# A change to a kernel

A Trainium2 kernel in raw Bass. Each change is traced through the code before it is run; then its result is given, and at the end why.

## The inputs

From the reference program:

~~~python
kernel_name = 'mk_xattn_seq_d4_seqx_r8_592f67'
~~~

The reference program's inputs, by name, type and shape:

~~~text
x: float32 [32, 64, 256]
ctx_2048: float32 [32, 64, 256]
mask_BxS2_ik0: int32 [32, 64]
mask_BxS2_bf1: bool [32, 64]
L0_xattn_ln1_scale: float32 [256]
L0_xattn_ln1_offset: float32 [256]
L0_xattn_wq1: float32 [256, 2048]
L0_xattn_bq1: float32 [2048]
L0_xattn_wk1: float32 [256, 2048]
L0_xattn_bk1: float32 [2048]
L0_xattn_wv1: float32 [256, 2048]
L0_xattn_bv1: float32 [2048]
L0_xattn_wo1: float32 [2048, 256]
L0_xattn_bo1: float32 [256]
L0_xattn_bias_k1: float32 [1, 1, 16, 128]
L0_xattn_bias_v1: float32 [1, 1, 16, 128]
L0_xattn_ln2_scale: float32 [256]
L0_xattn_ln2_offset: float32 [256]
L0_xattn_wq2: float32 [256, 2048]
L0_xattn_bq2: float32 [2048]
L0_xattn_wk2: float32 [256, 2048]
L0_xattn_bk2: float32 [2048]
L0_xattn_wv2: float32 [256, 2048]
L0_xattn_bv2: float32 [2048]
L0_xattn_wo2: float32 [2048, 256]
L0_xattn_bo2: float32 [256]
L0_xattn_bias_k2: float32 [1, 1, 16, 128]
L0_xattn_bias_v2: float32 [1, 1, 16, 128]
L0_xattn_ln_mlp_scale: float32 [256]
L0_xattn_ln_mlp_offset: float32 [256]
L0_xattn_w_fc1: float32 [256, 1024]
L0_xattn_b_fc1: float32 [1024]
L0_xattn_w_fc2: float32 [1024, 256]
L0_xattn_b_fc2: float32 [256]
L1_xattn_q_w: float32 [256, 256]
L1_xattn_q_b: float32 [256]
L1_xattn_kv_w: float32 [256, 512]
L1_xattn_kv_b: float32 [512]
L1_xattn_out_w: float32 [256, 256]
L1_xattn_out_b: float32 [256]
L1_xattn_postnorm_w: float32 [256]
L1_xattn_mlp_w1: float32 [256, 1024]
L1_xattn_mlp_b1: float32 [1024]
L1_xattn_mlp_w2: float32 [1024, 256]
L1_xattn_mlp_b2: float32 [256]
L2_xattn_ln1_w: float32 [256]
L2_xattn_ln1_b: float32 [256]
L2_xattn_q_w: float32 [256, 256]
L2_xattn_q_b: float32 [256]
L2_xattn_k_w: float32 [256, 256]
L2_xattn_k_b: float32 [256]
L2_xattn_v_w: float32 [256, 256]
L2_xattn_v_b: float32 [256]
L2_xattn_cproj_w: float32 [256, 256]
L2_xattn_cproj_b: float32 [256]
L2_xattn_ln2_w: float32 [256]
L2_xattn_ln2_b: float32 [256]
L2_xattn_fc_w: float32 [256, 1024]
L2_xattn_fc_b: float32 [1024]
L2_xattn_proj_w: float32 [1024, 256]
L2_xattn_proj_b: float32 [256]
L3_xattn_Wg: float32 [32, 64]
L3_xattn_bg: float32 [32]
L3_xattn_Wtheta: float32 [32, 64]
L3_xattn_btheta: float32 [32]
L3_xattn_Wphi: float32 [32, 64]
L3_xattn_bphi: float32 [32]
L3_xattn_Wz: float32 [64, 32]
L3_xattn_bz: float32 [64]
L3_xattn_gamma: float32 [64]
L3_xattn_beta: float32 [64]
~~~

## The kernel

This version passes the check below. Parts that the changes do not touch are left out, as marked.

~~~python
import math
from contextlib import ExitStack
import numpy as np
import concourse.bass as bass
from concourse import mybir
from concourse.alu_op_type import AluOpType as ALU
F32 = mybir.dt.float32
F32R = mybir.dt.float32r
I32 = mybir.dt.int32
U8 = mybir.dt.uint8
BF16 = mybir.dt.bfloat16
ACT = mybir.ActivationFunctionType
AX = mybir.AxisListType
P = 128
NB, SEQ, D = 32, 64, 256
TOK = NB * SEQ
TILES = TOK // P
KT = D // P
FF = 4 * D
FT = FF // P
CH = 512
NCH = TOK // CH
TPC = CH // P
BPC = CH // SEQ
# ... lines 25 to 27 left out
NHP = H0 // 2
STEPS = 2 * NHP * NCH
KEYS0 = SEQ + 1
CI = 32
PACK = 2048
PCOLS = PACK + 8
NPACK = 2 * NHP + 8
# ... lines 35 to 45 left out
ARENA = 12432
PJB = (0, 1, 2, 3)
ROWS = ("bo1", "bo2", "b_fc2", "out_b", "mlp_b2", "cproj_b", "proj_b", "bg")
class Steps:
    def __init__(self, sem, base):
        self.sem, self.base = sem, base
    def at(self, n):
        return n + (self.base + 1)
class Stage:
    def __init__(self, sem, ahead):
        self.sem, self.total, self.ahead = sem, ahead, ahead
# ... lines 57 to 60 left out
def build(nc, wpack, ctxT, ctx_tok, x_in, mask1, mask2, cols_in, rows_in, vb_in, out, spill):
    ctx = ExitStack()
    with ctx:
        def sb(name, cols, dt=F32):
            return ctx.enter_context(nc.sbuf_tensor(name, [P, cols], dt))
        def semaphore(name):
# ... lines 67 to 76 left out
        def cut(t, k):
            return t.rearrange("p (k n) -> p k n", k=k)
# ... lines 79 to 82 left out
        x_sb = cut(sb("x_sb", TILES * D)[:, :], TILES)
        ch = [sb(f"ch{i}", 2 * KT * TOK, F32R)[:, :] for i in range(2)]
        cT, hT = ([cut(t[:, s * KT * TOK:(s + 1) * KT * TOK], KT) for t in ch] for s in range(2))
        W = [[sb(f"W{b}{i}", PACK, F32R)[:, :] for i in range(2)] for b in range(2)]
        raw = sb("raw", PCOLS)
        hbias = [sb(f"hbias{b}", 8)[:, :] for b in range(2)]
        cols = sb("cols", NCOL)
        rows = cut(sb("rows", len(ROWS) * D)[:, :], len(ROWS))
# ... lines 91 to 95 left out
        ps = ctx.enter_context(nc.psum_tensor("ps", [P, 8, 512], F32))
# ... lines 97 to 106 left out
        def row(name):
            return rows[:, ROWS.index(name), :]
        ident = col("ident", 0, P)
        s_cols, s_rows, s_raw, s_vb, s_hb, s_mask, s_spill, s_back, s_out = (
            semaphore("s_" + s) for s in "cols rows raw vb hb mask spill back out".split())
# ... lines 112 to 114 left out
        def wait(e, sem, n):
            if n > 0:
                e.wait_ge(sem, n)
# ... lines 118 to 120 left out
        def split3(e, dst, lhs, rhs, start, stop):
            for n, (a, b) in enumerate(((0, 0), (0, 1), (1, 0))):
                last = e.matmul(dst, lhs[a], rhs[b], start=start and n == 0, stop=stop and n == 2,
                                skip_group_check=True)
            return last
        (w_used,) = (s.phase(NPACK) for s in stages("", 0, "w_used"))
        (w_lo,) = stages("pool", 2, "w_lo")
        (v_diff,) = stages("pool", 2, "v_diff")
        w_lo, v_diff = (s.phase(NPACK) for s in (w_lo, v_diff))
        NPAIR = 2 * NHP
        hb_ok = semaphore("hb_ok")
        F_PIECES = 4
        FIRST = (1, 2, 0, 3)
        (p_hi,) = (s.phase(NPACK) for s in stages("", 0, "p_hi"))
        f_hi, f_lo = (s.phase(NPACK * F_PIECES) for s in stages("", 0, "f_hi f_lo"))
        vraw = arena[:, ARENA - 4 * D:ARENA - 2 * D]
        vdiff = [arena[:, ARENA - (2 - b) * D:ARENA - (1 - b) * D] for b in range(2)]
        def two(t, h):
            return 2 * t + h + 1
        def pack_read(e, n):
            if n >= NPAIR:
                e.wait_ge(w_used.sem, w_used.at(n - NPAIR))
            elif n >= 0:
                e.wait_ge(a_wo, two(n * NCH + NCH - 1, 1))
        def pair_bias(e, n):
# ... lines 146 to 159 stand in the diff
        def quarter(k):
            return slice(k * PACK // F_PIECES, (k + 1) * PACK // F_PIECES)
        def first_act(e, i):
            a = quarter(FIRST[i])
            e.wait_ge(s_first[i], 16)
            e.activation(W[0][0][:, a], raw[:, a], ACT.Copy).then_inc(f_hi.sem, 1)
        def first_dve(e, i):
            a = quarter(FIRST[i])
            e.wait_ge(f_hi.sem, f_hi.at(i))
            e.tensor_tensor(W[0][1][:, a], raw[:, a], W[0][0][:, a].bitcast(F32), ALU.subtract).then_inc(f_lo.sem, 1)
            if i == F_PIECES - 1:
                e.wait_ge(f_lo.sem, f_lo.at(i))
                e.sem_inc(w_lo.sem, 1)
        def piece_act(e, n, nth, k):
            a = quarter(k)
            e.wait_ge(s_raw, n * 16)
            e.activation(W[n % 2][0][:, a], raw[:, a], ACT.Copy).then_inc(f_hi.sem, 1)
        def piece_dve(e, n, nth, k):
            a = quarter(k)
            e.wait_ge(f_hi.sem, f_hi.at(nth * F_PIECES + k))
            e.tensor_tensor(W[n % 2][1][:, a], raw[:, a], W[n % 2][0][:, a].bitcast(F32), ALU.subtract).then_inc(f_lo.sem, 1)
            if k == F_PIECES - 1:
                e.wait_ge(f_lo.sem, piece(nth, k))
                e.wait_ge(w_lo.sem, w_lo.at(n - 1))
                e.sem_inc(w_lo.sem, 1)
        def piece(nth, k):
            return f_lo.at(nth * F_PIECES + k)
        def sp_loads(e):
            x_tiles = x_in.rearrange("(t p) d -> p t d", p=P)
            ctx_cols = ctxT.rearrange("(k p) n -> p k n", p=P)
            def chunk_x(c):
                e.dma_start(x_sb[:, c * TPC:(c + 1) * TPC, :], x_tiles[:, c * TPC:(c + 1) * TPC, :]).then_inc(s_x[c], 16)
            def chunk_ctx(c):
                e.dma_start(ctxraw[:, :, c * CH:(c + 1) * CH], ctx_cols[:, :, c * CH:(c + 1) * CH]).then_inc(s_ctx[c], 16)
            def first(i):
                e.dma_start(raw[:, quarter(FIRST[i])], wpack[0, :, quarter(FIRST[i])]).then_inc(s_first[i], 16)
            chunk_x(0)
            e.dma_start(cols[:, :], cols_in[:, :]).then_inc(s_cols, 16)
            chunk_ctx(0)
            first(0)
            e.dma_start(raw[:, PACK:PCOLS], wpack[0, :, PACK:PCOLS]).then_inc(s_hb, 16)
            first(1)
            e.dma_start(vraw, vb_in[0, :].partition_broadcast(P)).then_inc(s_vb, 16)
            first(2)
# ... lines 204 to 213 stand in the diff
                e.dma_start(raw[:, :], wpack[bass.ds(n, 1), :, :].rearrange("a p n -> (a p) n")).then_inc(s_raw, 16)
                e.wait_ge(v_diff.sem, v_diff.at(n - 1))
                e.dma_start(vraw, vb_in[bass.ds(n, 1), :].rearrange("a d -> (a d)").partition_broadcast(P)).then_inc(s_vb, 16)
            with e.Fori(NPAIR, NPACK) as n:
                e.wait_ge(w_lo.sem, w_lo.at(n - 1))
                e.dma_start(raw[:, :], wpack[bass.ds(n, 1), :, :].rearrange("a p n -> (a p) n")).then_inc(s_raw, 16)
        ATTEND = 2 * CH + 2 * BPC * KEYS0 + 2 * TPC * D + TPC * 2 * KEYS0 + 2 * TPC * P
        ctxraw = cut(arena[:, ATTEND:ATTEND + KT * TOK], KT)
        c_hi, c_lo = (s.phase(NCH * KT) for s in stages("", 0, "c_hi c_lo"))
        def context_act(e, c):
            a = slice(c * CH, (c + 1) * CH)
            e.wait_ge(s_ctx[c], 16)
            for k in range(KT):
                e.activation(cT[0][:, k, a], ctxraw[:, k, a], ACT.Copy).then_inc(c_hi.sem, 1)
        def context_dve(e, c):
            a = slice(c * CH, (c + 1) * CH)
            for k in range(KT):
                e.wait_ge(c_hi.sem, c_hi.at(c * KT + k))
                e.tensor_tensor(cT[1][:, k, a], ctxraw[:, k, a], cT[0][:, k, a].bitcast(F32), ALU.subtract).then_inc(c_lo.sem, 1)
# ... lines 233 to 241 left out
        vare, r0, ra, rb, rc, rstd, minus_half = (small[:, 40 + 4 * i:44 + 4 * i] for i in range(7))
        (s_small,) = (s.phase(1) for s in stages("", 0, "s_small"))
# ... lines 244 to 247 left out
        class Norm:
# ... lines 249 to 258 left out
            def split(self, e, c, l=0):
                e.wait_ge(self.s["lo"].sem, self.s["lo"].at(l * (NCH * KT) + c * KT + (KT - 1)))
# ... lines 261 to 283 left out
            def dve_x(self, e, c, l=0):
# ... lines 285 to 296 left out
                e.wait_ge(s["T"].sem, s["T"].at(g * KT - 1))
# ... lines 298 to 307 left out
            def dve_lo(self, e, c, l=0):
                for k in range(KT):
                    e.wait_ge(self.s["hi"].sem, self.s["hi"].at((l * NCH + c) * KT + k))
                    e.tensor_tensor(hT[1][:, k, bass.ds(c * CH, CH)], tn[:, k, :],
                                                      hT[0][:, k, bass.ds(c * CH, CH)].bitcast(F32), ALU.subtract).then_inc(self.s["lo"].sem, 1)
# ... lines 313 to 315 left out
            def pool_pow(self, e, c, l=0):
                g = l * NCH + c
                if self.kind != "none":
                    e.wait_ge(self.s["var"].sem, self.s["var"].at(g))
                    e.tensor_tensor(r0, vare, minus_half, ALU.pow).then_inc(self.s["pow"].sem, 1)
            def pool_row(self, e, c, row, l=0):
                g = l * NCH + c
                if row is not None:
                    e.wait_ge(self.s["x"].sem, self.s["x"].at(g))
                    settled(e)
                    xs = x_sb[:, bass.ds(c * TPC, TPC), :]
                    e.tensor_tensor(xs, xs, each(row, TPC), ALU.add).then_inc(self.x_plus.sem, 1)
            def pe(self, e, c, banks, l=0):
                g = l * NCH + c
                e.wait_ge(self.s["x"].sem, self.s["x"].at(g))
                e.wait_ge(self.s["ev"].sem, self.s["ev"].at(g * KT - 1))
                for k in range(KT):
                    for j in range(TPC):
                        ins = e.transpose(ps[:, banks[k], j * P:(j + 1) * P], xn[:, j, k * P:(k + 1) * P], ident)
                    ins.then_inc(self.s["T"].sem, 1)
# ... lines 336 to 339 left out
                ins.then_inc(self.s["T"].sem, 1)
# ... lines 341 to 343 left out
            def act_part(self, e, c, banks, part, l=0):
                s, g, k = self.s, l * NCH + c, part % KT
                if part < KT:
                    e.wait_ge(s["T"].sem, s["T"].at(g * KT + k))
                    e.wait_ge(s["lo"].sem, s["lo"].at(g * KT - 1))
                    settled(e)
                    e.activation(tn[:, k, :], ps[:, banks[k], :], ACT.Identity,
                                              bias=self.affine(l, KT + k), scale=self.affine(l, k)).then_inc(s["ev"].sem, 1)
                else:
                    e.wait_ge(s["ev"].sem, s["ev"].at(g * KT + k))
                    e.activation(hT[0][:, k, bass.ds(c * CH, CH)], tn[:, k, :], ACT.Copy).then_inc(s["hi"].sem, 1)
# ... lines 355 to 357 left out
        qs, ks, vs, sm, pts = got[0:2], *([cut(g, k) for g in got[a:b]] for a, b, k in ((2, 4, BPC), (4, 6, TPC), (6, 7, TPC), (7, 9, TPC)))
# ... lines 359 to 361 left out
        asum, arec = small[:, 96:96 + 2 * TPC], small[:, 112:112 + 2 * TPC]
        spare = small[:, 174:175]
        a_k, a_q, a_V, a_S, a_T, a_O, a_wo = (
            semaphore("a_" + s) for s in "keys queries values scores probsT heads out".split())
        a_ke, a_qe, a_exp, a_pt, a_oh = (
            semaphore("a_" + s) for s in "keys_copied queries_copied exp probs_copied heads_hi".split())
        a_kb, a_ve, a_mx, a_sub, a_sum, a_rec, a_nrm, a_ol, a_acc = (
            semaphore("a_" + s) for s in "bias_key values_copied max sub sum recip normed heads_lo added".split())
        pt_zero = semaphore("pt_zero")
        BS, BT, BO = (4, 5), 6, (7, 6)
        norm0 = Norm("layer", 1e-5, lambda l, j: col("ln1", l * 2 * KT + j), times=3)
        LAYER = NHP * NCH
        def key_slots(h):
            return slice(1 - h, 1 - h + SEQ)
# ... lines 376 to 385 stand in the diff
            else:
                e.wait_ge(w_lo.sem, w_lo.at(t // NCH))
# ... lines 388 to 404 stand in the diff
            e.wait_ge(a_kb, t // NCH + 1)
            for h in range(2):
                e.wait_ge(a_ke, two(t, h))
                e.wait_ge(a_qe, two(t, h))
                wait(e, a_sub, two(t - 1, h))
                for n in range(BPC):
                    r = n % 2 * SEQ
                    ins = e.matmul(ps[r:r + SEQ, BS[h], n // 2 * KEYS0:(n // 2 + 1) * KEYS0],
                                   qs[h][:, n * SEQ:(n + 1) * SEQ], ks[h][:, n, :], start=True, stop=True)
                ins.then_inc(a_S, 1)
        def pe_project(e, t, off, src, bank, h):
            c, w = t % NCH, W[t // NCH % 2]
            for k in range(KT):
                a = off + k * D + h * DH0
                ins = split3(e, ps[:, bank, :], [x[:, a:a + DH0] for x in w],
                             [x[:, k, c * CH:(c + 1) * CH] for x in src], k == 0, k == KT - 1)
            return ins
        def pe_values(e, t, j):
            c, w = t % NCH, W[t // NCH % 2]
            for i in range(2):
                a = (c * TPC + 2 * j + i) * P
                for k in range(KT):
                    ins = split3(e, ps[:, j, i * D:(i + 1) * D], [x[:, k, a:a + P] for x in cT],
                                 [x[:, (4 + k) * D:(5 + k) * D] for x in w], i == 0 and k == 0, k == KT - 1)
            ins.then_inc(a_V, 1)
        def pe_out(e, t, banks):
            w = W[t // NCH % 2]
            if t < NCH:
                pack_ready(e, t, 3)
            e.wait_ge(a_ol, two(t, 1))
            for j in range(2):
                for i in range(2):
                    a = (2 * j + i) * P
                    for h in range(2):
                        ins = split3(e, ps[:, banks[j], i * D:(i + 1) * D], [x[:, a:a + P] for x in oT[h]],
                                     [x[:, (6 + h) * D:(7 + h) * D] for x in w], i == 0 and h == 0, h == 1)
                ins.then_inc(a_wo, 1)
        def pe_transpose(e, t):
            e.wait_ge(a_nrm, t + 1)
            wait(e, a_ol, two(t - 1, 1))
            for n in range(TPC):
                ins = e.transpose(ps[:, BT, n * P:(n + 1) * P], sm[:, n, 1:1 + 2 * SEQ], ident)
            ins.then_inc(a_T, 1)
        def pe_heads(e, t):
            e.wait_ge(a_ve, two(t, 1))
            for h in range(2):
                e.wait_ge(a_pt, two(t, h if h == 0 else 1))
                wait(e, a_ol, two(t - 1, h))
                for n in range(TPC):
                    ins = e.matmul(ps[:, BO[h], n * P:(n + 1) * P], vs[t % 2][:, n, h * DH0:(h + 1) * DH0],
# ... lines 455 to 508 stand in the diff
            e.wait_ge(a_T, t + 1)
            src = cut(ps[:, BT, :], TPC)
            for h in range(2):
                wait(e, a_O, two(t - 1, h))
                own = src[h * SEQ:(h + 1) * SEQ]
                e.activation(pts[h][0:SEQ, :, 0:SEQ], own[:, :, 0:SEQ], ACT.Copy)
                e.activation(pts[h][SEQ:P, :, SEQ:P], own[:, :, SEQ:P], ACT.Copy).then_inc(a_pt, 1)
        def act_heads(e, t):
            wait(e, a_wo, two(t - 1, 1))
            for h in range(2):
# ... lines 519 to 530 stand in the diff
            for t in range(-1, STEPS):
                u = t + 1
                last = u == STEPS
                if t >= 0:
                    for h in range(2):
# ... lines 536 to 558 stand in the diff
                    act_probs(e, t)
                for h in range(2):
# ... lines 561 to 588 stand in the diff
            e.scalar_tensor_tensor(oT[h][1], ps[:, BO[h], :], head_col(t, 3, h), oT[h][0].bitcast(F32),
                                   ALU.add, ALU.subtract).then_inc(a_ol, 1)
        def dve_shift(e, t, h):
            cells = cut(ps[:, BS[h], 0:TPC * KEYS0], TPC)
            e.wait_ge(a_S, two(t, h))
            e.tensor_reduce(amax[h], cells, axis=AX.X, op=ALU.max).then_inc(a_mx, 1)
            e.wait_ge(a_mx, two(t, h))
            wait(e, a_T, t)
            e.tensor_tensor(sm[:, :, h * KEYS0:(h + 1) * KEYS0], cells, many(amax[h], KEYS0), ALU.subtract).then_inc(a_sub, 1)
        def dve_scale(e, t):
            e.wait_ge(a_exp, two(t, 1))
            e.tensor_reduce(asum, sm.rearrange("p n (h k) -> p (n h) k", h=2), axis=AX.X, op=ALU.add).then_inc(a_sum, 1)
# ... lines 601 to 606 left out
        def dve_add(e, t, banks):
            l, c = t // LAYER, t % NCH
            for j in range(2):
                e.wait_ge(a_wo, two(t, j))
                if t % LAYER < NCH:
                    e.wait_ge(norm0.x_plus.sem, norm0.x_plus.at(l * NCH + c))
                wait(e, a_acc, two(t - NCH, j))
                xs = x_sb[:, c * TPC + 2 * j:c * TPC + 2 * j + 2, :]
                e.tensor_tensor(xs, cut(ps[:, banks[j], :], 2), xs, ALU.add).then_inc(a_acc, 1)
        def dve_stats(e, l, c):
            if l == 0:
                e.wait_ge(s_x[c], 16)
            else:
                e.wait_ge(a_acc, two(l * LAYER - NCH + c, 1))
            norm0.dve_stats(e, c, l)
        def dve_attend(e):
            e.memset(minus_half, -0.5).then_inc(s_small.sem, 1)
# ... lines 624 to 632 stand in the diff
            for t in range(-1, STEPS):
                u = t + 1
                last = u == STEPS
                if t >= 1:
                    dve_heads(e, t - 1, 0)
                if t >= 0:
                    dve_shift(e, t, 0)
                if t >= 1:
                    dve_heads(e, t - 1, 1)
# ... lines 642 to 650 stand in the diff
                        at = 0 if h == 0 else SEQ
                        ins = e.tensor_copy(ks[h][:, :, at:at + 1], each(head_col(u, 2, h), BPC))
# ... lines 653 to 667 stand in the diff
                    wait(e, a_O, two(u - 2, 1))
# ... lines 669 to 678 stand in the diff
                    context_dve(e, t + 2)
# ... lines 680 to 686 stand in the diff
            return None
        def pool_attend(e):
            e.wait_ge(s_small.sem, s_small.at(0))
            norm0.pool_pow(e, 0)
            e.wait_ge(s_hb, 16)
            e.tensor_copy(hbias[0], raw[:, PACK:PCOLS]).then_inc(hb_ok, 1)
            pair_bias(e, 0)
# ... lines 694 to 719 stand in the diff
        M |= zip("gl res".split(), stages("dve", 2, "m_gl m_res"))
        gelu, resid = arena[:, 0:2 * CH], cut(arena[:, 2 * CH:2 * CH + TILES * D], TILES)
        gelu = cut(gelu, 2)
        gsp = [[split_arena[:, a * CH:(a + 1) * CH] for a in b] for b in ((0, 2), (3, 1))]
        (r_plus,) = stages("pool", 2, "r_plus")
        class Next:
            lead = after_act = asp_read = None
            def __init__(self):
                self.after = {}
        def mlp(which, func, norm, nxt, out_row, residual, seam, front):
            s = {k: v.phase(NCH * (1 if k == "res" else FT)) for k, v in M.items()}
            xr, x0 = (r_plus.phase(NCH), 0) if residual is not None else (norm.x_plus, 2 * NCH if which == 0 else 0)
            l = 2 if which == 0 else 0
            pack = (2 * NHP, 2 * NHP + 3, 2 * NHP + 6)[which]
            w1 = [w.rearrange("p (q k n) -> p q k n", k=KT, n=D) for w in W[pack % 2]]
# ... lines 735 to 753 stand in the diff
                    g = c * FT + f
# ... lines 755 to 760 stand in the diff
                        if part == "stats" and not first:
                            e.wait_ge(s["res"].sem, s["res"].at(m))
                        elif part == "stats" and which == 0:
                            e.wait_ge(a_acc, two(STEPS - NCH + m, 1))
# ... lines 765 to 775 stand in the diff
            def act(e, c, first, last):
                for f in range(FT):
                    g = c * FT + f
                    e.wait_ge(s["W1"].sem, s["W1"].at(g))
                    e.wait_ge(s["gl"].sem, s["gl"].at(g - 2))
                    e.activation(gelu[:, f % 2, :], ps[:, f % 2, :], func, bias=col(f"fb{which}", f)).then_inc(s["gel"].sem, 1)
                    e.wait_ge(s["gel"].sem, s["gel"].at(g))
                    e.wait_ge(s["W2"].sem, s["W2"].at(g - 2))
                    if first and f == 0 and front.asp_read is not None:
                        e.wait_ge(*front.asp_read)
                    e.activation(gsp[f % 2][0], gelu[:, f % 2, :], ACT.Copy).then_inc(s["gh"].sem, 1)
# ... lines 787 to 793 stand in the diff
            @by_chunks
            def pool(e, c, first, last):
                if first and which == 0:
                    for j in range(1, NCH):
                        norm.pool(e, j, row(out_row), l)
                if first and which:
                    norm.pool(e, NCH - 1, norm.row)
                if residual is not None:
                    if first:
                        e.wait_ge(s_back, 16)
                    rt = base[:, bass.ds(c * TPC, TPC), :]
                    settled(e)
                    e.tensor_tensor(rt, rt, each(row(out_row), TPC), ALU.add).then_inc(xr.sem, 1)
                if not first and nxt is not None:
                    nxt.pool(e, c - 1, nxt.row)
# ... lines 809 to 814 left out
            def start(e):
                norm.split(e, 0, l)
                e.wait_ge(w_lo.sem, w_lo.at(pack))
# ... lines 818 to 820 left out
            def pe(e, c, first, last):
                for f in range(FT):
                    if first and f == 0:
                        up(e, 0, 2)
                    elif first and f == 1:
                        pass
                    elif f + 1 < FT:
                        up(e, c, f + 1)
                    elif not last:
# ... lines 830 to 848 stand in the diff
                if last:
                    e.wait_ge(s["W2"].sem, s["W2"].at(NCH * FT - 1))
                    e.sem_inc(w_used.sem, 1)
            return s, start, Parts(pe, act, dve, pool)
        G = H1 // 2
        PW = 2 * DH1
        HT = CH // 2
        mask_ready = semaphore("mask_ready")
        class Slots:
            ON_ACT, ON_DVE = ("q", "kc", "kh", "v"), ("out", "row")
# ... lines 859 to 877 left out
        def narrow(layer, norm, nxt, qb, kb, vb, out_row, mask, before, then):
# ... lines 879 to 889 left out
            BT, BP, BJ = (4, 5), (6,) if own else (5, 6), (7, 5) if own else (7, 4)
            S_done, T_done, P_done, J_in, A_out, q_mask, V_out, kv_done = (
                semaphore(f"h{layer}_{n}") for n in "scores probsT values filled act_out qmask dve_out keysvalues".split())
            max_done, sub_done, exp_done, p_copied, inv_done, mul_done, hi_done, lo_done, x_bias, sel_done, b_split, v_zero = (
                semaphore(f"h{layer}_{n}") for n in "max sub exp copied inv mul hi lo xbias sel bsplit vzero".split())
# ... lines 895 to 907 left out
            sel32, sel, spare = small[:, 168:172], small[:, 172:174].bitcast(BF16), small[:, 174:175]
# ... lines 909 to 951 left out
                    return use[1].s["ev"].sem, use[1].s["ev"].at(use[2] * KT + use[3])
# ... lines 953 to 1030 left out
            def pe_transpose(e, u):
                e.wait_ge(exp_done, u + 1)
                if u:
                    e.wait_ge(p_copied, u)
                for half in range(2):
                    use = slots.newest.get((u, BT[half])) or (slots.newest.get((-1, BT[half])) if u == 0 else None)
                    if use is not None:
                        e.wait_ge(*out_of(use))
                    if BT[half] == BP[0] and u:
                        e.wait_ge(mul_done, u)
                    for n in range(4):
                        ins = e.transpose(ps[:, BT[half], n * P:(n + 1) * P], t[u % 2][:, 4 * half + n, :], ident)
                ins.then_inc(T_done, 1)
            def pe_values(e, u):
# ... lines 1045 to 1063 left out
                e.wait_ge(norm.s["ev"].sem, norm.s["ev"].at((NCH - 1) * KT - 1))
# ... lines 1065 to 1150 left out
            def act_hi(e, w):
                p, part = (w // 2, slice(w % 2 * SEQ, (w % 2 + 1) * SEQ)) if own else (w, slice(0, P))
# ... lines 1153 to 1175 left out
            def dve_lo(e, w):
                p, part = (w // 2, slice(w % 2 * SEQ, (w % 2 + 1) * SEQ)) if own else (w, slice(0, P))
                e.wait_ge(hi_done, w + 1)
                e.tensor_tensor(asp[p % 2][1][:, :, part], cut(o[:, 0:KT * UB * SEQ], KT),
                                asp[p % 2][0][:, :, part].bitcast(F32), ALU.subtract).then_inc(lo_done, 1)
            def dve(e):
# ... lines 1182 to 1194 left out
                for u in range(NU + 1):
# ... lines 1196 to 1232 left out
                    step, first = (8, 9) if own else (4, 5)
# ... lines 1234 to 1297 left out
        next0, next1, next2 = Next(), Next(), Next()
# ... lines 1299 to 1309 left out
        next0.lead = mlp0_start
        next0.after = {0: Parts(pe_last_values, act_last_probs, nothing, None), 1: Parts(nothing, act_last_split, dve_last_split, None),
                       2: Parts(pe_last_out, nothing, dve_last_out, None), 3: Parts(nothing, act_piece(2), dve_piece(2), None),
                       4: Parts(nothing, act_piece(3), dve_piece(3), None)}
        next1.lead, next1.after_act = mlp1_start, fetch_residual
        next2.lead, next2.after_act = mlp2_start, nothing
        F_done, pj_done, zT_done, Y_done, wy_done, z_exp, fT_ok, yT_ok, z_max, z_neg, tp_ok, z_rec, gx_ok, wy_ok, z_st, z_nrm = (
            semaphore(f"z_{n}") for n in
# ... lines 1318 to 1334 left out
            e.wait_ge(mlp2["res"].sem, mlp2["res"].at(0))
# ... lines 1336 to 1341 left out
            e.wait_ge(mlp2["res"].sem, mlp2["res"].at(NCH - 1))
# ... lines 1343 to 1389 left out
        def act_tiles(e):
            for t in range(TILES + 2):
# ... lines 1392 to 1396 left out
                if t < TILES:
# ... lines 1398 to 1401 left out
                    for q in range(4):
                        ins = e.activation(ff[b][:, q, :], ps[:, 2 + q // 2, q % 2 * D:(q % 2 + 1) * D], ACT.Exp,
                                           bias=zneg[b][:, q:q + 1], accum_out=zsum[b][:, q:q + 1])
# ... lines 1405 to 1538 left out
def kernel(**inputs):
# ... lines 1540 to 1549 left out
    for a in (1, 2):
        g = {n: v[f"{f0}{n}{a}"] for n in ("wq", "wk", "wv", "wo", "bq", "bk", "bv", "bias_k", "bias_v")}
        for w in range(NHP):
            c = slice(w * 2 * DH0, (w + 1) * 2 * DH0)
            bias = [g[n].reshape(-1)[c].reshape(2, DH0).T for n in ("bq", "bk", "bias_k", "bias_v")]
# ... lines 1555 to 1564 left out
    wpack = np.stack([np.concatenate(p, axis=1) for p in packs])
# ... lines 1566 to 1604 left out
    rows = np.concatenate([v[f0 + "bo1"], v[f0 + "bo2"], v[f0 + "b_fc2"], v[f1 + "out_b"], v[f1 + "mlp_b2"],
# ... lines 1606 to 1620 left out
~~~

## The check

Each version is built for the chip and then run in the instruction-level simulator with its race detector on. The run must end, and the outputs must be finite and agree with the reference within bounds. A version can fail by a data race, a semaphore race, a deadlock, NaN or inf, wrong values, a read of memory that it has not written, or a refusal by the build. The simulator fills memory that was never written with NaN and refuses most reads of bytes that still belong to an earlier tile.

## Change 1, to the kernel above

~~~diff
--- before.py
+++ after.py
@@ -146,14 +146,16 @@
             e.wait_ge(s_vb, n * 16 + 16)
             pack_read(e, n - 2)
             e.tensor_tensor(vdiff[n % 2], vraw[:, 0:D], vraw[:, D:2 * D], ALU.subtract).then_inc(v_diff.sem, 1)
+        def pair_columns(e, n):
+            pair_bias(e, n)
+            e.wait_ge(s_raw, n * 16)
+            e.tensor_copy(hbias[n % 2], raw[:, PACK:PCOLS]).then_inc(hb_ok, 1)
         def split_pool(e, n, nth):
             b = n % 2
             if n < NPAIR:
-                pair_bias(e, n)
+                pair_columns(e, n)
             e.wait_ge(s_raw, n * 16)
             pack_read(e, n - 2)
-            if n < NPAIR:
-                e.tensor_copy(hbias[b], raw[:, PACK:PCOLS])
             e.tensor_copy(W[b][0], raw[:, 0:PACK]).then_inc(p_hi.sem, 1)
             e.wait_ge(p_hi.sem, p_hi.at(nth))
             e.tensor_tensor(W[b][1], raw[:, 0:PACK], W[b][0].bitcast(F32), ALU.subtract).then_inc(w_lo.sem, 1)
@@ -204,10 +206,10 @@
             chunk_x(1)
             chunk_ctx(1)
             first(3)
-            e.dma_start(rows.rearrange("p r d -> p (r d)"), rows_in[:].partition_broadcast(P)).then_inc(s_rows, 16)
             for c in (2, 3):
                 chunk_x(c)
                 chunk_ctx(c)
+            e.dma_start(rows.rearrange("p r d -> p (r d)"), rows_in[:].partition_broadcast(P)).then_inc(s_rows, 16)
             e.wait_ge(hb_ok, 1)
             with e.Fori(1, NPAIR) as n:
                 e.wait_ge(w_lo.sem, w_lo.at(n - 1))
@@ -376,10 +378,7 @@
         def head_col(t, what, h):
             return hbias[t // NCH % 2][:, 2 * what + h:2 * what + h + 1]
         def bias_ready(e, t):
-            if t // NCH == 0:
-                e.wait_ge(hb_ok, 1)
-            else:
-                e.wait_ge(w_lo.sem, w_lo.at(t // NCH))
+            e.wait_ge(hb_ok, t // NCH + 1)
         def pack_ready(e, t, k):
             if t // NCH == 0:
                 e.wait_ge(f_lo.sem, f_lo.at(k))
@@ -388,17 +387,16 @@
         def norm_turn(t, first, later):
             for l in range(3):
                 c = t - LAYER * l + (later if l else first)
-                if 0 <= c < NCH and (l or c) and not (l == 2 and c > 1):
+                if 0 <= c < NCH and (l or c) and not (l == 2 and c):
                     return l, c
             return None
         def pe_norm(e, t, first):
-            n = norm_turn(t, 2, 2)
+            n = norm_turn(t, 1, 2)
             if n is not None and (n[0] == 0) == first:
-                if t >= 0:
-                    e.wait_ge(a_sub, two(t, 1))
+                e.wait_ge(a_sub, two(t, 1))
                 norm0.pe(e, n[1], BS, n[0])
         def pe_scores(e, t):
-            n = norm_turn(t - 1, 2, 2)
+            n = norm_turn(t - 1, 1, 2)
             if t == 0 or n is not None:
                 l, c = n or (0, 0)
                 e.wait_ge(norm0.s["ev"].sem, norm0.s["ev"].at((l * NCH + c) * KT + KT - 1))
@@ -455,54 +453,58 @@
                                    pts[h][:, n, :], start=True, stop=True)
                 ins.then_inc(a_O, 1)
         def pe_attend(e):
-            e.wait_ge(s_cols, 16)
-            norm0.pe(e, 0, BS)
+            e.wait_ge(pt_zero, 1)
+            for n in range(WARM):
+                e.matmul(ps[:, 7, 0:P], pts[0][:, 0, :], pts[0][:, 0, :], start=True, stop=True)
             for t in range(-1, STEPS):
                 u = t + 1
                 last = u == STEPS
                 if t >= 0:
                     pe_scores(e, t)
-                if not last:
-                    if u % NCH == 0:
-                        pack_ready(e, u, 0)
-                    if u < NCH:
-                        e.wait_ge(c_lo.sem, c_lo.at(u * KT + KT - 1))
-                    for h in range(2):
-                        wait(e, a_ve, two(t, h))
-                        pe_project(e, u, 2 * D, cT, h, h).then_inc(a_k, 1)
+                if last:
+                    e.wait_ge(a_ve, two(t, 1))
+                    next0.lead(e)
+                    pe_transpose(e, t)
+                    pe_out(e, t - 1, (2, 3))
+                    continue
+                if u % NCH == 0:
+                    pack_ready(e, u, 0)
+                if u < NCH:
+                    e.wait_ge(c_lo.sem, c_lo.at(u * KT + KT - 1))
+                for h in range(2):
+                    wait(e, a_ve, two(t, h))
+                    pe_project(e, u, 2 * D, cT, h, h).then_inc(a_k, 1)
+                if t < 0:
+                    e.wait_ge(s_cols, 16)
+                    norm0.pe(e, 0, BS)
+                pe_norm(e, t, True)
                 if t >= 1:
                     pe_out(e, t - 1, (2, 3))
                 pe_norm(e, t, False)
-                if last:
-                    e.wait_ge(a_ve, two(t, 1))
-                    next0.lead(e)
-                    e.wait_ge(a_acc, two(t - 1, 1))
                 for j in range(2):
-                    if not last:
-                        if u == 0:
-                            pack_ready(e, u, 1)
-                        e.wait_ge(a_ke, two(u, j))
-                        pe_values(e, u, j)
+                    if u == 0:
+                        pack_ready(e, u, 1)
+                    e.wait_ge(a_ke, two(u, j))
+                    pe_values(e, u, j)
                     if t >= 0 and j == 0:
                         pe_transpose(e, t)
-                if not last:
-                    if u == 0:
-                        pack_ready(e, u, 2)
-                    if u % LAYER < NCH:
-                        norm0.split(e, u % NCH, u // LAYER)
-                    for h in range(2):
-                        wait(e, a_acc, two(t - 1, h))
-                        pe_project(e, u, 0, hT, 2 + h, h).then_inc(a_q, 1)
-                pe_norm(e, t, True)
-                if t >= 0 and not last:
+                if u == 0:
+                    pack_ready(e, u, 2)
+                if u % LAYER < NCH:
+                    norm0.split(e, u % NCH, u // LAYER)
+                for h in range(2):
+                    wait(e, a_acc, two(t - 1, h))
+                    pe_project(e, u, 0, hT, 2 + h, h).then_inc(a_q, 1)
+                if t >= 0:
                     pe_heads(e, t)
         def pe_last_values(e):
             pe_heads(e, STEPS - 1)
         def pe_last_out(e):
             pe_out(e, STEPS - 1, BS)
-        def act_norm(e, t, first, parts):
-            n = norm_turn(t, 2, 2)
-            if n is not None and (n[0] == 0) == first:
+        WARM = 16
+        def act_norm(e, t, parts):
+            n = norm_turn(t, 1, 2)
+            if n is not None:
                 for part in parts:
                     norm0.act_part(e, n[1], BS, part, n[0])
         def act_probs(e, t):
@@ -519,12 +521,14 @@
                 e.wait_ge(a_O, two(t, h))
                 e.activation(oT[h][0], ps[:, BO[h], :], ACT.Identity, bias=head_col(t, 3, h)).then_inc(a_oh, 1)
         def act_attend(e):
-            e.wait_ge(s_cols, 16)
+            e.wait_ge(s_small.sem, s_small.at(0))
+            e.activation(spare, minus_half[:, 0:1], ACT.Copy)
             context_act(e, 0)
             first_act(e, 0)
+            e.wait_ge(s_cols, 16)
+            first_act(e, 1)
             norm0.act_part(e, 0, BS, 0)
             norm0.act_part(e, 0, BS, 1)
-            first_act(e, 1)
             norm0.act_part(e, 0, BS, 2)
             norm0.act_part(e, 0, BS, 3)
             first_act(e, 2)
@@ -536,23 +540,23 @@
                         cells = sm[:, :, h * KEYS0:(h + 1) * KEYS0]
                         e.wait_ge(a_sub, two(t, h))
                         e.activation(cells, cells, ACT.Exp, scale=1.0 / math.sqrt(DH0)).then_inc(a_exp, 1)
-                if not last:
-                    if u % NCH == 0:
-                        bias_ready(e, u)
-                    for h in range(2):
-                        wait(e, a_S, two(t, h))
-                        e.wait_ge(a_k, two(u, h))
-                        e.activation(ks[h][:, :, key_slots(h)], cut(ps[:, h, :], BPC), ACT.Identity,
-                                     bias=head_col(u, 1, h)).then_inc(a_ke, 1)
-                if t < 0:
-                    context_act(e, 1)
-                act_norm(e, t, False, range(KT))
                 if last:
                     e.activation(spare, col("one"), ACT.Gelu)
                     e.wait_ge(a_q, two(t, 1))
-                    piece_act(e, NPAIR + 1, 1, 0)
-                    act_norm(e, t, False, range(KT, 2 * KT))
+                    piece_act(e, NPAIR + 1, 2, 0)
                     continue
+                if u % NCH == 0:
+                    bias_ready(e, u)
+                for h in range(2):
+                    wait(e, a_S, two(t, h))
+                    e.wait_ge(a_k, two(u, h))
+                    e.activation(ks[h][:, :, key_slots(h)], cut(ps[:, h, :], BPC), ACT.Identity,
+                                 bias=head_col(u, 1, h)).then_inc(a_ke, 1)
+                if t < 0:
+                    context_act(e, 1)
+                act_norm(e, t, range(KT))
+                if t in (0, 1, 2):
+                    act_norm(e, t, range(KT, 2 * KT))
                 if t == 0:
                     e.wait_ge(pt_zero, 1)
                 if t >= 0:
@@ -561,28 +565,30 @@
                     wait(e, a_S, two(t, h))
                     e.wait_ge(a_q, two(u, h))
                     e.activation(qs[h], ps[:, 2 + h, :], ACT.Identity, bias=head_col(u, 0, h)).then_inc(a_qe, 1)
-                act_norm(e, t, False, range(KT, 2 * KT))
-                act_norm(e, t, True, range(KT))
+                if t >= NCH:
+                    act_norm(e, t, range(KT, 2 * KT))
                 if t < 0:
                     first_act(e, 3)
                 if t >= 0:
                     act_heads(e, t)
-                act_norm(e, t, True, range(KT, 2 * KT))
                 if t in (0, 1):
                     context_act(e, t + 2)
+                if t == 1:
+                    for k in range(F_PIECES):
+                        piece_act(e, 1, 1, k)
         def act_last_probs(e):
             act_probs(e, STEPS - 1)
         def act_last_split(e):
             act_heads(e, STEPS - 1)
-            piece_act(e, NPAIR + 1, 1, 1)
+            piece_act(e, NPAIR + 1, 2, 1)
         def act_piece(k):
             def run(e):
                 if k == F_PIECES - 1:
                     pack_read(e, NPAIR - 1)
-                piece_act(e, NPAIR + 1, 1, k)
+                piece_act(e, NPAIR + 1, 2, k)
             return run
         def dve_piece(k):
-            return lambda e: piece_dve(e, NPAIR + 1, 1, k)
+            return lambda e: piece_dve(e, NPAIR + 1, 2, k)
         def dve_heads(e, t, h):
             e.wait_ge(a_oh, two(t, h))
             wait(e, a_wo, two(t - 1, 1))
@@ -624,9 +630,9 @@
             e.memset(pts[0], 0.0)
             e.memset(pts[1], 0.0).then_inc(pt_zero, 1)
             dve_stats(e, 0, 0)
-            norm0.dve_x(e, 0)
             context_dve(e, 0)
             first_dve(e, 0)
+            norm0.dve_x(e, 0)
             first_dve(e, 1)
             norm0.dve_lo(e, 0)
             first_dve(e, 2)
@@ -642,9 +648,11 @@
                 if t >= 0:
                     dve_shift(e, t, 1)
                     dve_scale(e, t)
-                if t in (0, 1, 2):
-                    norm0.dve_lo(e, t + 1)
-                if u % NCH == 0 and not last:
+                if last:
+                    piece_dve(e, NPAIR + 1, 2, 0)
+                    dve_add(e, t - 1, (2, 3))
+                    continue
+                if u % NCH == 0:
                     bias_ready(e, u)
                     wait(e, a_S, two(t, 1))
                     for h in range(2):
@@ -653,15 +661,17 @@
                     ins.then_inc(a_kb, 1)
                 if t >= 1:
                     dve_add(e, t - 1, (2, 3))
+                lo = norm_turn(t, 1, 2)
+                if t in (0, 1, 2):
+                    norm0.dve_lo(e, lo[1], lo[0])
+                if t == 0:
+                    first_dve(e, 3)
+                if t == 2:
+                    for k in range(F_PIECES):
+                        piece_dve(e, 1, 1, k)
                 turn = norm_turn(t, 2, 3)
                 if turn is not None:
                     dve_stats(e, *turn)
-                if t < 0:
-                    norm0.dve_x(e, 1)
-                    context_dve(e, 1)
-                if last:
-                    piece_dve(e, NPAIR + 1, 1, 0)
-                    continue
                 e.wait_ge(v_diff.sem, v_diff.at(u // NCH))
                 for j in range(2):
                     e.wait_ge(a_V, two(u, j))
@@ -669,10 +679,9 @@
                     e.tensor_tensor(vs[u % 2][:, 2 * j:2 * j + 2, :], cut(ps[:, j, :], 2),
                                     each(vdiff[u // NCH % 2], 2), ALU.add).then_inc(a_ve, 1)
                 if t < 0:
-                    first_dve(e, 3)
-                elif turn is not None:
+                    context_dve(e, 1)
+                if turn is not None:
                     norm0.dve_x(e, turn[1], turn[0])
-                lo = norm_turn(t, 2, 2)
                 if lo is not None and lo[0]:
                     norm0.dve_lo(e, lo[1], lo[0])
                 if t in (0, 1):
@@ -680,7 +689,7 @@
         def dve_last_split(e):
             for h in range(2):
                 dve_heads(e, STEPS - 1, h)
-            piece_dve(e, NPAIR + 1, 1, 1)
+            piece_dve(e, NPAIR + 1, 2, 1)
         def dve_last_out(e):
             dve_add(e, STEPS - 1, BS)
         def nothing(e, t=None):
@@ -694,26 +703,28 @@
             norm0.pool_pow(e, 1)
             norm0.pool_pow(e, 2)
             e.wait_ge(s_rows, 16)
+            e.wait_ge(norm0.s["x"].sem, norm0.s["x"].at(2))
             norm0.pool_row(e, 0, row("bo1"))
+            norm0.pool_pow(e, 3)
+            e.wait_ge(norm0.s["x"].sem, norm0.s["x"].at(3))
             norm0.pool_row(e, 1, row("bo1"))
-            norm0.pool_pow(e, 3)
-            norm0.pool_row(e, 2, row("bo1"))
-            norm0.pool_row(e, 3, row("bo1"))
-            for n in range(1, NHP + 1):
-                split_pool(e, n, n - 1)
+            pair_columns(e, 1)
+            for c in (2, 3):
+                e.wait_ge(a_nrm, c + 1)
+                norm0.pool_row(e, c, row("bo1"))
+            for n in range(2, NHP + 1):
+                split_pool(e, n, n - 2)
             for c in range(NCH):
                 norm0.pool(e, c, row("bo2"), 1)
             for n in range(NHP + 1, 2 * NHP + 1):
-                split_pool(e, n, n - 1)
+                split_pool(e, n, n - 2)
             norm0.pool(e, 0, row("b_fc2"), 2)
-        FAST = iter(range(2, NPACK))
-        POOLED = iter(range(NPAIR, NPACK))
+        FAST = iter(range(3, NPACK))
+        POOLED = iter(range(NPAIR - 1, NPACK))
         def by_chunks(chunk):
             def run(e):
-                chunk(e, 0, True, False)
-                with e.Fori(1, NCH - 1) as c:
-                    chunk(e, c, False, False)
-                chunk(e, NCH - 1, False, True)
+                for c in range(NCH):
+                    chunk(e, c, c == 0, c == NCH - 1)
             return run
         M = dict(zip("W1 W2".split(), stages("pe", 2, "m_W1 m_W2")))
         M |= zip("gel gh".split(), stages("act", 2, "m_gel m_gh"))
@@ -735,19 +746,29 @@
             w2 = [cut(w, FT) for w in W[(pack + 1) % 2]]
             base = x_sb if residual is None else residual
             nth = None if seam is None else next(FAST)
-            banks = (6, 7)
+            norm_banks = ((6, 7), (6, 7), (4, 5), (4, 5))
+            acc_banks = (2, 4, 6, 2)
             def norm_work(engine, f, c, first):
-                if first and which == 0:
-                    table = {"dve": {2: [("lo", 1), ("stats", 2)], 3: [("x", 2)], 4: [("stats", 3)], 5: [("x", 3)],
-                                     6: [("lo", 2)], 7: [("lo", 3)]},
-                             "pe": {4: [("T", 2)], 6: [("T", 3)]},
-                             "act": {5: [(0, 2), (1, 2)], 6: [(2, 2), (3, 2)], 7: [(k, 3) for k in range(2 * KT)]}}
-                    return [(norm, part, m, l) for part, m in table[engine].get(f, ())]
+                if which == 0 and FT * c + f < FT + 4 and (first or engine != "dve" or f != 1):
+                    table = {"dve": {0: [("stats", 1)], 1: [("x", 1)], 2: [("stats", 2)], 4: [("x", 2)],
+                                     5: [("lo", 1), ("stats", 3)], 6: [("x", 3)], 7: [("lo", 2)], FT + 3: [("lo", 3)]},
+                             "pe": {3: [("T", 1)], 5: [("T", 2)], FT: [("T", 3)]},
+                             "act": {4: [(0, 1), (1, 1)], 5: [(2, 1), (3, 1)], 6: [(0, 2), (1, 2)], 7: [(2, 2), (3, 2)],
+                                     FT + 1: [(0, 3), (1, 3)], FT + 2: [(2, 3), (3, 3)]}}
+                    if first or FT * c + f in table[engine]:
+                        return [(norm, part, m, l) for part, m in table[engine].get(FT * c + f, ())]
                 n, m = (norm, NCH - 1) if first else (nxt, c - 1)
                 if n is None:
                     return []
                 table = {"dve": {1: "stats", 2: "x", FT - 1: "lo"}, "pe": {3: "T"}, "act": {4 + i: i for i in range(2 * KT)}}
                 return [(n, table[engine][f], m, 0)] if f in table[engine] else []
+            def result(e, c):
+                e.wait_ge(s["W2"].sem, s["W2"].at(c * FT + (FT - 1)))
+                e.wait_ge(xr.sem, xr.at(c + x0))
+                tiles = slice(c * TPC, (c + 1) * TPC)
+                b = acc_banks[c]
+                e.tensor_tensor(x_sb[:, tiles, :], ps[:, b:b + 2, :].rearrange("p b (t d) -> p (b t) d", d=D),
+                                base[:, tiles, :], ALU.add).then_inc(s["res"].sem, 1)
             @by_chunks
             def dve(e, c, first, last):
                 for f in range(FT):
@@ -755,6 +776,8 @@
                     e.wait_ge(s["gh"].sem, s["gh"].at(g))
                     e.wait_ge(s["W2"].sem, s["W2"].at(g - 2))
                     e.tensor_tensor(gsp[f % 2][1], gelu[:, f % 2, :], gsp[f % 2][0].bitcast(F32), ALU.subtract).then_inc(s["gl"].sem, 1)
+                    if f == 0 and not first:
+                        result(e, c - 1)
                     if first and f in front.after:
                         front.after[f].dve(e)
                     for n, part, m, turn in norm_work("dve", f, c, first):
@@ -765,11 +788,8 @@
                         {"stats": n.dve_stats, "x": n.dve_x, "lo": n.dve_lo}[part](e, m, turn)
                     if last and seam is not None and f in (2, 4, 6):
                         piece_dve(e, seam, nth, f // 2 - 1)
-                e.wait_ge(s["W2"].sem, s["W2"].at(c * FT + (FT - 1)))
-                e.wait_ge(xr.sem, xr.at(c + x0))
-                rt = base[:, bass.ds(c * TPC, TPC), :]
-                e.tensor_tensor(x_sb[:, bass.ds(c * TPC, TPC), :],
-                                              ps[:, 2:4, :].rearrange("p b (t d) -> p (b t) d", d=D), rt, ALU.add).then_inc(s["res"].sem, 1)
+                if last:
+                    result(e, c)
                 if last and seam is not None:
                     piece_dve(e, seam, nth, F_PIECES - 1)
             @by_chunks
@@ -787,7 +807,7 @@
                     if first and f in front.after:
                         front.after[f].act(e)
                     for n, part, m, turn in norm_work("act", f, c, first):
-                        n.act_part(e, m, banks, part, turn)
+                        n.act_part(e, m, norm_banks[c], part, turn)
                     if last and seam is not None and f % 2:
                         e.wait_ge(s["W1"].sem, s["W1"].at((NCH - 1) * FT + f))
                         piece_act(e, seam, nth, f // 2)
@@ -830,19 +850,22 @@
                         norm.split(e, c + 1, l)
                         up(e, c + 1, 0)
                     if first and f % 2 == 0:
-                        e.wait_ge(f_lo.sem, piece(2 * which + 1, f // 2))
+                        e.wait_ge(f_lo.sem, piece(2 * which + 2, f // 2))
                     e.wait_ge(s["gl"].sem, s["gl"].at(c * FT + f))
-                    if f == 0:
-                        e.wait_ge(s["res"].sem, s["res"].at(c - 1))
+                    if f == 0 and c == NCH - 1:
+                        e.wait_ge(s["res"].sem, s["res"].at(0))
+                    if f == 0 and c == 2 and (which == 0 or nxt is not None):
+                        n = nxt if nxt is not None else norm
+                        e.wait_ge(n.s["ev"].sem, n.s["ev"].at(KT - 1))
                     for j in range(TPC):
-                        ins = split3(e, ps[:, 2 + j // 2, j % 2 * D:(j % 2 + 1) * D],
+                        ins = split3(e, ps[:, acc_banks[c] + j // 2, j % 2 * D:(j % 2 + 1) * D],
                                      [g[:, j * P:(j + 1) * P] for g in gsp[f % 2]],
                                      [w[:, f, :] for w in w2], f == 0 and j % 2 == 0, f == FT - 1)
                     ins.then_inc(s["W2"].sem, 1)
                     if first and f in front.after:
                         front.after[f].pe(e)
                     for n, _, m, turn in norm_work("pe", f, c, first):
-                        n.pe(e, m, banks, turn)
+                        n.pe(e, m, norm_banks[c], turn)
                     if last and f == FT - 2:
                         e.wait_ge(s["W1"].sem, s["W1"].at(NCH * FT - 1))
                         e.sem_inc(w_used.sem, 1)
~~~

### Trace

**Step 1. The hunks in order.**
- Pool helpers: new `pair_columns` (pair_bias, wait `s_raw`, copy `raw[:, PACK:PCOLS]` to `hbias[n % 2]`, `hb_ok` +1); `split_pool` calls it.
- SP loads: the `rows` DMA moves behind the chunk 2 and 3 loads.
- `bias_ready` waits `hb_ok` >= pair + 1 instead of `w_lo`.
- `norm_turn` and `pe_norm`: layer-0 turns come one step later, and turn 2 keeps only chunk 0.
- `pe_attend`: 16 warm-up matmuls into bank 7, a new order, and an early `last` branch.
- `act_attend`: a dummy activation on `spare`, hi parts earlier, and pack 1 split by `piece_act(e, 1, 1, k)` at t = 1.
- `dve_attend`: `first_dve(3)` at t = 0, pack 1 split by `piece_dve(e, 1, 1, k)` at t = 2, stats and x reordered.
- `pool_attend`: extra `x` and `a_nrm` waits; `pair_columns(e, 1)` alone; splits from n = 2 with nth = n - 2; FAST and POOLED shifted.
- MLP: the chunk loop is unrolled, accumulation uses banks (2, 4, 6, 2) and their successors, `norm_banks` is new, and `result` is deferred by a chunk.

**Step 2. Start of PE, ACT and DVE.** Do the warm-up matmuls read written memory? They read `pts[0]` after `e.wait_ge(pt_zero, 1)`, and that increment sits on the memset of `pts[1]`, which follows the memset of `pts[0]` on the in-order VectorE queue. Bank 7 is next written by `pe_heads` on the same engine, with start=True. The dummy activation reads `minus_half` after `s_small`. All of these close.

**Step 3. Deadlock at t = -1?** PE takes keys (`f_lo.at(0)`, `c_lo.at(1)`), then `norm0.pe(e, 0, BS)`. DVE does stats, `context_dve(0)`, `first_dve(0)`, then x(0). ACT does context, `first_act(0)`, `first_act(1)`, then parts 0 to 3. T needs x(0), which needs `f_hi.at(0)`, and that is issued ahead of ACT's part 0. Values need `f_lo.at(1)` and `a_ke`, both produced without needing values. Queries need `f_lo.at(2)` and lo(0), both in the DVE prologue. No cycle.

**Step 4. t = 0.** `norm_turn(0, 1, 2)` gives (0, 1). PE waits `a_sub` 2 and x(1); DVE made x(1) at the end of t = -1 from `norm_turn(-1, 2, 3)`. ACT parts 0 to 3 then run, DVE's lo(1) follows, and PE's `norm0.split(1)` passes. `first_dve(3)` waits on `first_act(3)`, issued at ACT's t = -1, and is needed by `pe_out(0)` only at t = 1. This one is satisfied.

**Step 5. Pool order.** pow(0..2) go first. The wait for x(2) needs only pow(2). pow(3) precedes the wait for x(3). `pool_row(2)` waits `a_nrm` 3, from step t = 2, and `dve_add(2)` comes only at t = 3; likewise row 3 waits for `a_nrm` 4 before `dve_add(3)` at t = 4. The incrementing lines of `a_nrm` are left out, but `pe_transpose(t)` needs the same value in step t. No cycle appears.

**Step 6. Who guards `raw` for pack 1?** Three readers now use it: ACT pieces, DVE pieces, and Pool's `e.tensor_copy(hbias[n % 2], raw[:, PACK:PCOLS])`. The refill for pack 2 is SP's loop with n = 2:
`e.wait_ge(w_lo.sem, w_lo.at(n - 1))`, then `e.dma_start(raw[:, :], ...)`.
That DMA writes all 2056 columns, columns 2048 to 2055 included. Before the change, `w_lo.at(1)` came from Pool's own `tensor_tensor` in `split_pool(1)`, issued behind the `hbias` copy on the same engine. After it, `w_lo.at(1)` comes from `piece_dve(e, 1, 1, 3)`: it waits for `f_lo` and `w_lo.at(0)`, then `e.sem_inc(w_lo.sem, 1)` on DVE. Neither wait covers Pool's copy.

**Step 7. Does another wait put Pool's copy first?** On SP the only `hb_ok` wait is `e.wait_ge(hb_ok, 1)` ahead of the loop, met by pair 0. The `v_diff.at(n - 1)` wait stands behind the raw DMA in each trip, so n = 2 reaches the raw DMA with only `v_diff.at(0)` assured. In addition, Pool's copy is issued after pair 1's `v_diff`.
On DVE through t = 2, `bias_ready` ran only for u = 0, with value 1; the next is u = 4 at t = 3. `v_diff.at(u // NCH)` is `at(0)` for u up to 3. `dve_add(1)` at t = 2 waits `x_plus.at(1)`, incremented by `pool_row(1)`, which stands directly before `pair_columns(e, 1)`. x(3) depends on pow(3), also earlier. `x_plus.at(2)` would cover the copy, but it is first waited for at t = 3.
On ACT, the pieces wait `s_raw` 16, and its `bias_ready` for pair 1 is also at t = 3. PE takes no `hb_ok`. So Pool may sit between `pool_row(1)` and the copy while DVE finishes its pieces and SP overwrites the columns. The read and the DMA write are unordered.

**Step 8. Is it reported even if the timing is kind?** Pool has only a 256-column subtraction and an 8-column copy there, so the copy probably lands first and the values stay right. The edge is still absent, and the race detector looks for such unordered accesses. For n >= 2 the split is back on Pool behind `pair_columns`, so only pair 1 is exposed.

**Step 9. Counters.** Pack 1 uses f pieces nth 1, pack NPAIR + 1 uses 2, FAST starts at 3, and PE waits `piece(2 * which + 2, ...)`: which = 0 gives 2. Pool nth runs 0 to NPAIR - 2, and POOLED starts at NPAIR - 1. `split_pool(2)` waits `s_raw` 32, which follows `w_lo.at(1)`, so the DVE and Pool increments are ordered. Counters agree.

**Step 10. MLP banks.** Chunk 1 writes 4 and 5 after `gl.at(8)`, which follows DVE's `dve_last_out` at f = 2. Chunk 2 writes 6 and 7 after the `ev` wait on the next norm's chunk 0, where there is a next norm. Chunk 3 writes 2 and 3 after `res.at(0)`. Norm transposes in (4, 5) during chunk 2 need x(1), which follows stats after res(1). A later MLP's chunk 0 waits `gl`, issued behind `result(3)` on DVE. No clash in the printed lines.

**Step 11. Weighing.** No stall, unwritten read or illegal operand was found. The fault met first is the missing order between Pool's pair 1 column copy and the SP load of pack 2 into `raw`. It is absent on every schedule, though wrong bytes would need a slow Pool. The forecast is a data race on `raw`.

Verdict before the run: it fails with a data race (chance of passing: 9 in 100).

### Result

The version failed with a data race.

~~~text
RaceCondition: Single-core race (core 0)
WRITE(raw) without proper synchronization with prior op READ(raw) which is Pool instruction #15, but this WRITE is only synchronized with Pool instructions through #13. The current op is SDMA packets on HWDGE queue of SP (qSPDynamicHW) engines 0,1,2,3,4,5,6,7,8,9,10,11,12,13,14,15 (#18 on engine 0).
Prior Instruction I-8480 :  PL TensorCopy wait:S[s_raw]>=16 out=[dt.float32@hbias1_set:[[8, 128], [1, 8]]] in=[dt.float32@raw_set+2048:[[2056, 128], [1, 8]]]  update:S[hb_ok]++1
Current Instruction I-81 :  SP DMACopy out=[dt.float32@raw_set:[[2056, 128], [1, 2056]], R64[SP_bcreg0_lo:SP_bcreg0_hi]] in=[dt.float32@wpack_set:R[SP_tmp_79][[2056, 128], [1, 2056]], R64[SP_bcreg0_lo:SP_bcreg0_hi]] queue=qSPDynamicHW mode=Copy oob_is_err=True cce_op=AluOpType.bypass single_packet=False ant_dge_precooked=True  update:S[s_raw]+=16
~~~

## Trying a fix

Steps 6 and 7 found it: Pool's TensorCopy of raw+2048 into hbias1 (Pool #15) has no edge to SP's pack 2 load, which is synchronized only through Pool #13. SP must wait for `hb_ok` >= n in each trip, since `hb_ok` counts exactly those copies.

~~~diff
--- before.py
+++ after.py
@@ -211,6 +211,6 @@
                 chunk_ctx(c)
             e.dma_start(rows.rearrange("p r d -> p (r d)"), rows_in[:].partition_broadcast(P)).then_inc(s_rows, 16)
-            e.wait_ge(hb_ok, 1)
             with e.Fori(1, NPAIR) as n:
+                e.wait_ge(hb_ok, n)
                 e.wait_ge(w_lo.sem, w_lo.at(n - 1))
                 e.dma_start(raw[:, :], wpack[bass.ds(n, 1), :, :].rearrange("a p n -> (a p) n")).then_inc(s_raw, 16)
~~~

Trip n = 1 keeps the old count of 1, and trip 2 now waits for the pair 1 copy. That copy needs only pack 1's load and `vb_in` row 1, both issued in trip 1, so no cycle arises. Later counts are already met behind `w_lo`, and all increments are ordered on Pool. The remaining risk is a fault further on, in the left-out parts or the MLP banks, hidden so far by this race. Chance of passing: 84 in 100.

The patched version passed the check.

The run confirms that the race on `raw` is gone and no other fault shows in the simulator; nothing ran on a chip. The patch cures the fault. The order it adds is one that the kernel needs, because pack 2's load overwrites the columns that pair 1's copy reads. From n = 3 the added wait repeats existing order. A DVE wait for `hb_ok` >= 2 ahead of the pieces `piece_dve(e, 1, 1, k)` should also serve, since `w_lo.at(1)` would then follow the copy; it was not run. "needs only pack 1's load" is false: Pool first runs `e.wait_ge(s_rows, 16)` and waits for x(2) and x(3). These waits close no cycle: the `rows` load is issued before SP's loop, and DVE makes x(2) at t = 0 and x(3) at t = 1 in the printed order, ahead of its pack 1 pieces at t = 2 and without pack 2.

## Why change 1 failed

The rule is in the code and the message: a DMA may overwrite bytes that another engine's compute instruction reads only when it is ordered, directly or through a chain of waits, after the completion of that read. Before the change, Pool's own `tensor_tensor(...).then_inc(w_lo.sem, 1)` stood behind the copy and protected it. The Trainium skill's architecture page says that engines run in parallel and synchronize only through semaphores, so a chip could load pack 2's biases into `hbias[1]`; this was not run.

The trace in hindsight. The forecast was right, and by the real cause. Step 6 found it by asking who increments `w_lo.at(1)`. Step 7 closed the other paths, and its limit at `x_plus.at(1)` agrees with the message's gap. Step 5 rested on left-out `a_nrm` increments, and said so. The result settles the missing order; it does not show whether bytes would differ, as step 8 supposed. The patched version leaves the MLP banks of step 10 as they were, which supports that step in the simulator.

To carry over. When the splitting of a shared staging buffer moves to other engines, list every remaining reader, small side columns included, and check that the refill's semaphore count still implies that each one has completed.
